# A change to a kernel

A Trainium2 kernel in raw Bass. Each change is traced through the code before it is run; then its result is given, and at the end why.

## The inputs

From the reference program:

~~~python
kernel_name = 'mk_hybrid_d1_jaxref_r4_53d7ef'
~~~

The reference program's inputs, by name, type and shape:

~~~text
L0_attn_a_X: float32 [2, 2048, 256]
L0_attn_a_ln1_w: float32 [2, 256]
L0_attn_a_ln1_b: float32 [2, 256]
L0_attn_a_ln2_w: float32 [2, 256]
L0_attn_a_ln2_b: float32 [2, 256]
L0_attn_a_WQ: float32 [2, 8, 256, 32]
L0_attn_a_WK: float32 [2, 8, 256, 32]
L0_attn_a_WV: float32 [2, 8, 256, 32]
L0_attn_a_gn_w: float32 [2, 256]
L0_attn_a_gn_b: float32 [2, 256]
L0_attn_a_WG: float32 [2, 256, 256]
L0_attn_a_WO: float32 [2, 256, 256]
L0_attn_a_ffn_w1: float32 [2, 256, 1024]
L0_attn_a_ffn_b1: float32 [2, 1024]
L0_attn_a_ffn_w2: float32 [2, 1024, 256]
L0_attn_a_ffn_b2: float32 [2, 256]
L0_attn_b_Wq: float32 [256, 256]
L0_attn_b_Wk: float32 [64, 256]
L0_attn_b_Wv: float32 [64, 256]
L0_attn_b_Wo: float32 [256, 256]
L0_attn_b_q_gain: float32 [16]
L0_attn_b_pair_mix: float32 [8, 2, 2]
L0_ffn_w_up: float32 [1024, 256]
L0_ffn_w_down: float32 [256, 1024]
~~~

## The kernel

This version passes the check below. Parts that the changes do not touch are left out, as marked.

~~~python
from contextlib import ExitStack
import numpy as np
import concourse.bass as bass
from concourse import mybir
F32 = mybir.dt.float32
F32R = mybir.dt.float32r
BF16 = mybir.dt.bfloat16
ALU = mybir.AluOpType
ACT = mybir.ActivationFunctionType
AX = mybir.AxisListType
P = 128
D = 256
KD = D // P
FF = 1024
MF = FF // P
B, S = 2, 2048
L = 2
T = B * S
# ... lines 19 to 21 left out
BT = TB * P
# ... lines 23 to 29 left out
def skewed(eng, body, n, first=1, last=1):
# ... lines 31 to 36 left out
def prefetch(eng, loads, loaded):
    for tile, dram in loads:
# ... lines 39 to 41 left out
def high_half(nc, job):
    src, hi, _ = job
# ... lines 44 to 52 left out
    return isinstance(b, int) and b == NB - 1
def after_last(b):
    return isinstance(b, int) and b > NB
def at_start(idx):
# ... lines 57 to 70 stand in the diff
        work = sb("scale_work", [P, 3, TB])
        powers = sb("powers", [P, 3, TB])
        xn, xt, xt_hi, xt_lo, mv, scale = lane
        h = sb("h", [P, R, BT])
        h_hi = sb("h_hi", [P, R, BT], F32R)
        h_lo = sb("h_lo", [P, R, BT], F32R)
        if ternary:
# ... lines 78 to 82 left out
            rms = sb("rms", [P, 2, TB])
# ... lines 84 to 88 left out
        if values is not None:
            v_sums = sb("v_weight_sums", [P, KD, H])
        if make_ternary:
# ... lines 92 to 99 left out
        if first_input is not None:
# ... lines 101 to 119 left out
        scale_done = sem("scale_done")
# ... lines 121 to 147 left out
        TOTAL = NB + (next_norm is not None)
        MEASURED = TOTAL + (next_norm == "ternary")
# ... lines 150 to 166 left out
        def first_after_begun(g):
            return begun and isinstance(g, int) and g == 3
        def closing(g):
            return (out_dram is not None or window is not None) and isinstance(g, int) and g == NB + 2
        def step_of(g):
            return g - 1 if begun and g < NB else g
        def adds_late(b):
            return window is not None and final_block(b)
        def rows(b, t=0, n=1):
            if window is not None and last_block(b):
                return X[:, bass.ds(t // 2 + NT // 2 * (t % 2), n), :]
            return X[:, bass.ds(TB * (b - NB) + t if last_block(b) or after_last(b) else TB * b + t, n), :]
        def fresh(b):
            return live(b, TOTAL) and not (ready and at_start(b)) and not done(b - 1)
        def done(b):
            return begun and isinstance(b, int) and b == 0
        def to_do(b):
            return live(b, NB) and not done(b)
        def unmeasured(b):
            return live(b, MEASURED) and not (isinstance(b, int) and b < KNOWN)
        @block.sync
        def _(sp):
            prefetch(sp, loads, prefetched)
            if first_input is not None:
                def body(i):
                    for k in range(2):
                        b = 2 * i + k
                        if live(b, NB):
                            at_least(sp, added, b - 1)
                            sp.dma_start(x_in[:, k, :, :],
                                         first_input[bass.ds(b, 1), :, :].rearrange(
# ... lines 198 to 202 left out
            if out_dram is not None:
                def body(i):
                    for k in range(2):
                        b = 2 * i + k
                        sp.wait_ge(y_done, YD * (b + 1))
                        sp.dma_start(out_dram[bass.ds(b, 1), :, :].rearrange("o (t p) d -> p (o t) d", p=P),
# ... lines 209 to 214 left out
                sp.dma_start(out_dram[bass.ds(b, 1), :, :].rearrange("o (t p) d -> p (o t) d", p=P),
                             rows(b, 0, TB)).then_inc(stored[0], 16)
                b = NB - 1
                for t in range(TB):
                    sp.wait_ge(y_done, YD * b + t + 1)
                    sp.dma_start(out_dram[bass.ds(b, 1), t * P:(t + 1) * P, :].rearrange("o p d -> p (o d)"),
# ... lines 221 to 223 left out
                for t in range(TB):
                    sp.wait_ge(stored_last[t], 16)
            if loads:
# ... lines 227 to 232 stand in the diff
                nc.gpsimd.memset(ones[:, :], 1.0).then_inc(powers_set, 1)
            pool.wait_ge(powers_set, 4 if ternary else 3)
            if make_ternary:
                nc.gpsimd.memset(all_ones[:, :], 1.0).then_inc(ones_set, 1)
            if ready:
                pool.sem_inc(work_done, KNOWN * (5 if ternary else 1))
                pool.sem_inc(scale_done, KNOWN)
            if window is not None:
                nc.gpsimd.memset(window["minus_half"][:, :], -0.5)
                nc.gpsimd.memset(window["padded"][:, :, :, :, :], 0.0)
                nc.gpsimd.memset(window["kt"][:, :, :, :], 0.0)
                nc.gpsimd.memset(window["v_odd"][:, :, :, WD:SEG], 1.0)
                nc.gpsimd.memset(window["sq"][:, :, WD:WD + 1], 1e-6)
                nc.gpsimd.memset(window["v_even"][:, :, :, :], 0.0).then_inc(v_cleared, 1)
                pool.wait_ge(v_cleared, 1)
                nc.gpsimd.memset(window["v_even"][:, :, :, WD:SEG], 1.0)
            def window_gain():
                gain = window["gain"]
                pool.wait_ge(prefetched, 16 * len(loads))
                nc.gpsimd.memset(gain[:, WH:WH + WKV], 1.0)
                apart(pool, pool_waited)
                nc.gpsimd.tensor_scalar(gain[:, 0:WH], gain[:, 0:WH], WD ** -0.5, None, ALU.mult).then_inc(gain_set, 1)
            def first_head_scales():
                rms = window["rms"]
                pool.wait_ge(gain_set, 1)
                pool.wait_ge(sq_sum_done, 1)
                nc.gpsimd.tensor_tensor(rms[:, 1, :], window["sq_sum"][:, :], window["minus_half"][:, :], ALU.pow
                                        ).then_inc(head_work, 1)
                pool.wait_ge(head_work, 1)
                nc.gpsimd.tensor_tensor(rms[:, 2, :], rms[:, 1, :], window["gain"][:, :], ALU.mult).then_inc(head_scaled, 1)
            def first_values(n):
                pool.wait_ge(raw_done, n + 1)
                v_cols = window["raw"][:, n, (WH + WKV) * WD:].rearrange("p (g d) -> p g d", g=WKV)
                apart(pool, pool_waited)
                nc.gpsimd.tensor_copy(window["v_odd"][:, n, :, 0:WD], v_cols).then_inc(values_done, 1)
                pool.wait_ge(values_done, 3 * n + 1)
                apart(pool, pool_waited)
                nc.gpsimd.tensor_copy(window["v_even"][0:WIN, n, :, 0:WD], v_cols[0:WIN]).then_inc(values_done, 1)
                pool.wait_ge(values_done, 3 * n + 2)
                apart(pool, pool_waited)
                nc.gpsimd.tensor_copy(window["v_even"][WIN:P, n + 2, :, 0:WD], v_cols[WIN:P]).then_inc(values_done, 1)
                pool.wait_ge(values_done, 3 * n + 3)
            def work_before(b):
                return 5 * b if ternary else NB + 5 * (b - NB) if after_last(b) else b
            def scales(b, k):
                if ternary or next_norm == "ternary" and (last_block(b) or after_last(b)):
# ... lines 279 to 286 left out
                nc.gpsimd.tensor_tensor(scale[:, k, :], work[:, 0, :], powers[:, 0, :], ALU.pow
                                        ).then_inc(scale_done, 1)
# ... lines 289 to 307 left out
            def plain_scale(b, k):
# ... lines 309 to 314 left out
                nc.gpsimd.tensor_tensor(scale[:, k, :], work[:, 0, :], powers[:, 0, :], ALU.pow
                                        ).then_inc(scale_done, 1)
            def last_scale(b, k):
                pool.wait_ge(work_done, work_before(b) + 5)
                at_least(pool, xn_done, b - 1)
                nc.gpsimd.tensor_tensor(scale[:, k, :], work[:, 2, :], powers[:, 2, :], ALU.pow
                                        ).then_inc(scale_done, 1)
# ... lines 322 to 335 left out
            def rows_rms(b):
                pool.wait_ge(ms_done, b + 1)
                nc.gpsimd.tensor_tensor(rms[:, 0, :], ms[:, :], powers[:, 1, :], ALU.pow).then_inc(rms_work, 1)
# ... lines 339 to 341 left out
                nc.gpsimd.tensor_scalar(rms[:, 1, :], rms[:, 0, :], 1e-8, None, ALU.add).then_inc(rms_work, 1)
            def add_constants(b, i, k):
                pool.wait_ge(xn_done, b + 1)
                blk = rows(b, 0, TB)
                if first_input is not None:
# ... lines 347 to 353 left out
                for t in range(TB):
                    last = nc.gpsimd.tensor_tensor(blk[:, t, :], blk[:, t, :], out_bias[:, :], ALU.add)
                last.then_inc(added, 1)
            def body(i):
                for k in range(2):
                    g = 2 * i + k
                    b = g - 2
                    if not ternary:
                        if unmeasured(g) and not first_after_begun(g):
                            scales(g, k)
                        if begun and isinstance(g, int) and g == 2:
# ... lines 365 to 385 left out
                            add_squares(b, 4, k)
                    if window is not None and final_block(b):
                        first_values(0)
                        first_head_scales()
                    if window is not None and at_third(g):
                        window_gain()
            skewed(pool, body, N, first=3 if begun else 2, last=2)
        @block.vector
        def _(dve):
            def statistics(b, t):
                if t == 0:
                    at_least(dve, mv_done, b)
                    if window is not None and last_block(b):
                        dve.wait_ge(y_done, YD * (NB // 2 + 1))
                nc.vector.bn_stats(stats[:, t, :], rows(b, t).rearrange("p o d -> p (o d)")).then_inc(stats_done, 1)
            def aggregate(b, k):
                at_least(dve, xn_done, b - 1)
                at_least(dve, scale_done, b - 1)
# ... lines 404 to 408 left out
            def inverse_scale(b, k):
                dve.wait_ge(work_done, 5 * (b + 1))
                at_least(dve, xn_done, b - 1)
                nc.vector.reciprocal(scale[:, k, :], work[:, 2, :]).then_inc(scale_done, 1)
            def normalise(b, k):
                if ternary and unmeasured(b) and not (window is not None and last_block(b)):
                    inverse_scale(b, k)
                dve.wait_ge(scale_done, b + 1)
# ... lines 417 to 426 left out
            def input_low(b, j, k):
                dve.wait_ge(xt_read, KD * b + j + 1)
                full = tp[j][:, :] if ternary else xt[:, j, :]
# ... lines 430 to 436 left out
            def residual(b, k):
                if ternary:
                    dve.wait_ge(rms_work, 2 * b + 2)
                    nc.vector.reciprocal(inv_rms[:, k, :], rms[:, 1, :]).then_inc(inv_done, 1)
                dve.wait_ge(inv_done if ternary else added, b + 1)
                for s in range(2):
                    dve.wait_ge(y_full, 2 * b + s + 1)
                    if not ternary:
# ... lines 445 to 453 left out
            def centre_values():
                vw = values.rearrange("p k (h d) -> p k h d", h=H)
                dve.wait_ge(prefetched, 16 * len(loads))
                nc.vector.tensor_reduce(v_sums[:, :, :], vw, axis=AX.X, op=ALU.add).then_inc(v_summed, 1)
# ... lines 458 to 481 left out
            def mix_weights(step):
                wo, mix, out_hi, out_lo = window["wo"], window["mix"], window["out_hi"], window["out_lo"]
                for a in range(2):
                    if step == 0:
                        if a == 0:
                            dve.wait_ge(prefetched, 16 * len(loads))
# ... lines 488 to 494 left out
                    if step == 2:
                        dve.wait_ge(mix_whole, a + 1)
                        nc.vector.tensor_copy(out_hi[:, a, :], mixed[:, 1, a, :]).then_inc(mix_high, 1)
# ... lines 498 to 501 left out
            def first_square_sums():
                dve.wait_ge(v_cleared, 1)
                dve.wait_ge(sq_done, 1)
                nc.vector.tensor_reduce(window["sq_sum"][:, :], window["sq"][:, :, :],
                                        axis=AX.X, op=ALU.add).then_inc(sq_sum_done, 1)
# ... lines 507 to 509 left out
                nc.vector.tensor_reduce(window["sq_sum"][:, :], window["sq"][:, :, :], axis=AX.X, op=ALU.add)
            def first_rotate():
                dve.wait_ge(raw_done, 1)
                heads, hd, rot = WH + WKV, WD // 2, window["rot"]
# ... lines 514 to 522 left out
            def first_pad():
                heads, rot = WH + WKV, window["rot"]
                dve.wait_ge(rot_done, 1)
                nc.vector.tensor_tensor(rot[:, 0, :, :], rot[:, 0, :, :], rot[:, 1, :, :], ALU.add).then_inc(rot_sum_done, 1)
# ... lines 527 to 532 left out
            def for_next_stage(g, m):
# ... lines 534 to 542 left out
                if g == 3 and m < len(halves):
                    dve.wait_ge(hi_done, m + 1)
                    low_half(nc, halves[m]).then_inc(lo_done, 1)
# ... lines 546 to 605 left out
        def _(act):
# ... lines 607 to 645 left out
            def first_raw(n):
# ... lines 647 to 651 left out
                nc.scalar.activation(window["raw"][:, n, :], tp[0][:, 0:(WH + 2 * WKV) * WD], ACT.Copy).then_inc(raw_done, 1)
            def for_next_stage(g, m):
# ... lines 654 to 658 left out
                if g == 3 and m == 0 and halves:
                    act.wait_ge(prefetched, 16 * len(loads))
                    if values is not None:
                        act.wait_ge(v_centred, 1)
                if g == 3 and m < len(halves):
                    high_half(nc, halves[m]).then_inc(hi_done, 1)
                if g == 2 and m >= 4 and make_ternary:
                    if m == 4:
                        act.wait_ge(prefetched, 16 * len(loads))
# ... lines 668 to 698 left out
        def _(pe):
# ... lines 700 to 768 left out
            def transpose_sums(b):
                pe.wait_ge(sums_moved, b + 1)
                nc.tensor.transpose(sqp[:, 0:P], sq_sums[:, :], ident[:, :]).then_inc(ms_full, 1)
            def first_project(n):
# ... lines 773 to 775 left out
                qkv = window["qkv"]
                todo = [(j, x, w) for j in range(KD) for x, w in ((xt_hi, qkv[0]), (xt_hi, qkv[1]), (xt_lo, qkv[0]))]
# ... lines 778 to 787 left out
            def made_before():
                if ready:
                    pe.sem_inc(tp_full, KD * BEGUN)
                if begun:
# ... lines 792 to 794 left out
            def body(i):
                for k in range(2):
                    g = 2 * i + k
                    b = g - 2
                    for m in range(MF):
# ... lines 800 to 806 left out
                        if ternary and m == 3 and live(b - 1, NB):
# ... lines 808 to 812 left out
                        if ternary and m == 5 and live(b - 1, NB):
                            transpose_sums(b - 1)
                        if ternary and m == 7 and final_block(b):
# ... lines 816 to 818 left out
                        if window is not None and final_block(b) and m == 5:
                            first_project(0)
                        if m < 2 and to_do(b - 1):
                            down_product(b - 1, m + MF - 2, 1 - k)
# ... lines 823 to 828 stand in the diff
CPB = S // BT
def retention_tables():
    half = HD // 2
    vec = (np.arange(0, HD, 2) + 0.4 * HD) / (1.4 * HD)
# ... lines 833 to 835 left out
    up = vec[None, :] ** power
    def dup(m):
        return np.repeat(m, 2, axis=-1)
    cos = np.stack([dup(np.cos(angle) * up), dup(np.cos(angle) / up)], 1)
    sin = np.stack([dup(np.sin(angle) * up), dup(np.sin(angle) / up)], 1)
    sin[..., 0::2] *= -1.0
    rotary = np.stack([cos, sin], 1).reshape(S // P, P, 2, 2, HD).transpose(1, 0, 2, 3, 4)
# ... lines 843 to 848 left out
    own = row[:, None] // HD == row[None, :] // HD
    state = carry[:, :, None] * own[:, None, :]
    causal = (row[None, :] >= row[:, None]).astype(np.float64)
    return {k: np.ascontiguousarray(v, np.float32) for k, v in
# ... lines 853 to 864 stand in the diff
            table_set = sb("table_set", [P, 1])
        stats = sb("stats", [P, TB, 6])
        work = sb("scale_work", [P, 2, 2, TB])
        scale = sb("scale", [P, 2, 2, 2, TB])
        minus_half = sb("minus_half", [P, 2 * H])
        xn, xt, xt_hi, xt_lo, mv, next_scale = lane
# ... lines 871 to 878 left out
        gt = sb("gate", [P, 2, KD, BT])
# ... lines 880 to 892 left out
        h, h_hi, h_lo = scratch
# ... lines 894 to 914 left out
        scale_done = sem("scale_done")
# ... lines 916 to 951 left out
        NH = NT // 2
# ... lines 953 to 955 left out
        TOTAL = NB + (next_norm is not None)
        def transposed(b, j):
            return tr[0] if first is not None and at_start(b) and j == 1 else tr[1]
        def rows(i, at, t, n=1):
            if last_block(2 * i + at) or after_last(2 * i + at):
                return X[:, bass.ds(TB * (2 * i + at - NB) + t, n), :]
            return X[:, bass.ds(TB * (i + at // 2 + CPB * (at % 2)) + t, n), :]
# ... lines 963 to 965 left out
        def _(sp):
            if first is not None:
                for t in range(TB):
                    sp.dma_start(X[:, t, :], first["x"][P * t:P * (t + 1), :]).then_inc(tile_loaded[t], 16)
                prefetch(sp, first["weights"][0:1], qkv_loaded)
                prefetch(sp, first["weights"][1:2], gate_loaded)
                prefetch(sp, first["tables"][0:2], rotary_loaded)
                for b in range(1, NB):
                    at = b // 2 + CPB * (b % 2)
                    if b == 2:
                        prefetch(sp, first["weights"][2:], weights_loaded)
                        prefetch(sp, first["tables"][2:], tables_loaded)
                    sp.dma_start(X[:, TB * at:TB * (at + 1), :],
                                 first["x"][BT * at:BT * (at + 1), :].rearrange("(t p) d -> p t d", p=P)
                                 ).then_inc(x_loaded[b], 16)
                sp.wait_ge(own_lo_done, len(first["halves"]))
            prefetch(sp, loads, prefetched)
# ... lines 983 to 988 stand in the diff
            pool.wait_ge(consts_set, 3)
            if first is None:
                pool.sem_inc(eps_added, 1)
                pool.sem_inc(first_scaled, 1)
                pool.sem_inc(scale_work, 4)
                pool.sem_inc(scale_done, 2)
            def scales(b, at):
# ... lines 996 to 1016 left out
                nc.gpsimd.tensor_scalar(scale[:, par, 1, 0:kinds, :], work[:, 1, 0:kinds, :], -1.0, None, ALU.mult
                                        ).then_inc(scale_done, 1)
# ... lines 1019 to 1026 left out
            def scale_in_place(b):
# ... lines 1028 to 1037 left out
                nc.gpsimd.tensor_scalar(scale[:, b, 1, 1, :], work[:, 1, 1, :], -1.0, None, ALU.mult
                                        ).then_inc(scale_done, 1)
# ... lines 1040 to 1090 left out
        def _(dve):
            def centre_values():
                vw = first["values"].rearrange("p k (h d) -> p k h d", h=H)
                dve.wait_ge(qkv_loaded, 16)
                nc.vector.tensor_reduce(v_sums[:, :, :], vw, axis=AX.X, op=ALU.add).then_inc(v_summed, 1)
# ... lines 1096 to 1101 left out
            def own_low(j):
                dve.wait_ge(own_hi_done, j + 1)
                low_half(nc, first["halves"][j]).then_inc(own_lo_done, 1)
# ... lines 1105 to 1157 left out
            def values(n, at):
                dve.wait_ge(v_full, n + 1)
                at_least(dve, y_full, n - 1)
                nc.vector.tensor_tensor(v[:, at % 2, :, :].rearrange("p h d -> p (h d)"), vp, decay[:, :], ALU.mult
                                        ).then_inc(v_done, 1)
# ... lines 1163 to 1175 left out
            def square_sums(q):
                dve.wait_ge(sq_done, q + 1)
                at_least(dve, rstd_done, q)
                nc.vector.tensor_reduce(sums[:, 0, :], y_sq[:, :, :].rearrange("p t (h d) -> p (t h) d", h=H),
                                        axis=AX.X, op=ALU.add).then_inc(sq_sum_done, 1)
# ... lines 1181 to 1258 left out
            def body(i):
# ... lines 1260 to 1262 left out
                for k in range(U):
# ... lines 1264 to 1275 left out
                    if first is not None and at_start(n - 1):
                        dve.wait_ge(tables_loaded, 16 * (len(first["tables"]) - 2))
# ... lines 1278 to 1319 left out
        def _(act):
            def normalise(b, i, at):
                act.wait_ge(scale_done, b + 1)
# ... lines 1323 to 1334 left out
            def own_high(j):
                high_half(nc, first["halves"][j]).then_inc(own_hi_done, 1)
# ... lines 1337 to 1419 left out
            def next_high(i, k):
                if isinstance(i, int) and (i, k) in HALVES:
                    act.wait_ge(prefetched, 16 * len(loads))
                    high_half(nc, halves[HALVES[i, k]]).then_inc(hi_done, 1)
            def body(i):
# ... lines 1425 to 1427 left out
                for k in range(U):
# ... lines 1429 to 1435 left out
                    if t % 2 == 0:
# ... lines 1437 to 1450 left out
                        if t == 2 and first is not None and at_start(b):
                            act.wait_ge(scale_done, 2)
# ... lines 1453 to 1455 left out
                    else:
                        if first is not None and at_start(i) and k == TB + 1:
                            act.wait_ge(early_loaded, 16 * len(first["early"]))
# ... lines 1459 to 1477 left out
                    if at_start(i) and k == U - 1 and first is not None:
                        act.wait_ge(scale_done, 1)
                        rows_in_place(0, i, 0)
                    if first is not None and at_start(n):
                        act.wait_ge(weights_loaded, 16 * (len(first["weights"]) - 2))
                        own_high(4)
                        act.wait_ge(tables_loaded, 16 * (len(first["tables"]) - 2))
# ... lines 1485 to 1493 left out
        def _(pe):
# ... lines 1495 to 1514 left out
            def project_values(n, at):
# ... lines 1516 to 1519 left out
                three(vp, tokens(at), lambda a, j: qkv[a][:, j, 2 * D:3 * D]).then_inc(v_full, 1)
# ... lines 1521 to 1621 left out
            if first is not None:
                pe.wait_ge(early_loaded, 16 * len(first["early"]))
# ... lines 1624 to 1682 left out
            def body(i):
# ... lines 1684 to 1686 left out
                for k in range(U):
# ... lines 1688 to 1713 left out
                    if at_start(n - 1):
                        project_heads(n + 1, b, k - AHEAD + 1)
                    if live(n, NT):
                        transpose_heads(n, k)
# ... lines 1718 to 1723 stand in the diff
PAIRS = WH // WKV // 2
SEG = 32
MASKED = -1e30
def window_tables():
# ... lines 1728 to 1735 left out
    own, before = np.where(m <= n, 0.0, MASKED), np.where(m > n, 0.0, MASKED)
    none = np.full((P, WIN), MASKED)
    kinds = [np.concatenate(x, 1) for x in ((own, none), (own, before), (before, own))]
    kinds.append(np.tile(np.eye(WIN), (2, 2)))
    at = (np.arange(P) % SEG)[:, None] + SEG * np.arange(WIN // SEG)[None, :]
# ... lines 1741 to 1753 stand in the diff
        mv = sb("mean_var", [P, 2, 2])
        work = sb("work", [P, 1])
        scale = sb("scale", [P, 2, 1])
        xn = sb("xn", [P, 2, D])
        next_xn, _, lane_hi, lane_lo, next_mv, next_scale = lane
# ... lines 1759 to 1778 left out
        next_stats_done, next_mv_done, next_work_done, next_scale_done, next_xn_done, next_tp_full, next_hi_done = (
            sem(f"next_{n}") for n in ("stats_done", "mv_done", "work_done", "scale_done", "xn_done", "tp_full", "hi_done"))
# ... lines 1781 to 1783 left out
        scale_done = sem("scale_done")
# ... lines 1785 to 1829 left out
        def head_sums(n):
            return third_sums if early(n - 1) else sq_sum
        def early(n):
# ... lines 1833 to 1843 left out
        def slot(at):
            return slice(P * (at % TB), P * (at % TB + 1))
        def row(i, k, lag):
            at = k - lag
# ... lines 1848 to 1853 stand in the diff
            pool.sem_inc(scale_done, TB)
            def begin():
                pool.sem_inc(v_work, 2)
                pool.sem_inc(eps_added, TB)
# ... lines 1858 to 1879 left out
            def norm_scale(n, k):
# ... lines 1881 to 1885 left out
                nc.gpsimd.tensor_tensor(scale[:, k % 2, :], work[:, :], minus_half[:, 0:1], ALU.pow
                                        ).then_inc(scale_done, 1)
            def values(n, k):
                r = k % R
                pool.wait_ge(raw_done, n + 1)
                at_least(pool, y_full, n - 1)
                v_cols = raw[:, k % 2, NH * WD:QKV].rearrange("p (g d) -> p g d", g=WKV)
                apart(pool, pool_waited)
                nc.gpsimd.tensor_copy(v_odd[:, r, :, 0:WD], v_cols).then_inc(v_work, 1)
                pool.wait_ge(v_work, 2 * n + 1)
                apart(pool, pool_waited)
                nc.gpsimd.tensor_copy(v_even[0:WIN, r, :, 0:WD], v_cols[0:WIN]).then_inc(v_work, 1)
                pool.wait_ge(v_work, 2 * n + 2)
                apart(pool, pool_waited)
                nc.gpsimd.tensor_copy(v_even[WIN:P, (r + 2) % R, :, 0:WD], v_cols[WIN:P]).then_inc(v_done, 1)
                pool.wait_ge(v_done, n + 1)
            def head_scales(n):
                pool.wait_ge(sq_sum_done, n + 1)
                nc.gpsimd.tensor_tensor(rms[:, 1, :], head_sums(n)[:, :], minus_half[:, :], ALU.pow
# ... lines 1905 to 1907 left out
                nc.gpsimd.tensor_tensor(rms[:, 2, :], rms[:, 1, :], gain[:, :], ALU.mult).then_inc(rms_done, 1)
            def even_keys(n, k):
# ... lines 1910 to 1913 left out
                nc.gpsimd.tensor_copy(kt[:, r, 2, :], kt[:, r, 0, :])
                nc.gpsimd.tensor_copy(kt[:, (r + 2) % R, 3, :], kt[:, r, 1, :]).then_inc(kt_moved, 1)
# ... lines 1916 to 1934 left out
        def _(dve):
# ... lines 1936 to 1939 left out
            for ready in (rot_done, rot_sum_done):
                dve.sem_inc(ready, 1)
            for ready in (stats_done, mv_done, xn_done):
                dve.sem_inc(ready, TB)
            dve.sem_inc(yt_ready, C0)
            dve.sem_inc(wo_done, C0)
            def next_statistics(tiles):
                for t in tiles:
                    nc.vector.bn_stats(next_stats[:, t, :], X[:, t, :]).then_inc(next_stats_done, 1)
# ... lines 1949 to 1972 left out
            def normalise(n, i, k, lag):
                dve.wait_ge(scale_done, n + 1)
# ... lines 1975 to 1998 left out
            def square_sums(n):
# ... lines 2000 to 2002 left out
                nc.vector.tensor_reduce(head_sums(n)[:, :], sq[:, :, :],
                                        axis=AX.X, op=ALU.add).then_inc(sq_sum_done, 1)
            def raw_out(n, k):
                dve.wait_ge(sq_done, n + 1)
                at_least(dve, v_done, n - 1)
                nc.vector.tensor_copy(raw[:, k % 2, :], pj[:, 0:QKV]).then_inc(raw_done, 1)
# ... lines 2009 to 2012 left out
            def pad(n, k):
# ... lines 2014 to 2016 left out
                nc.vector.tensor_tensor(
                    padded[:, k % 2, :, :, 0:WD].rearrange("p c g d -> p (c g) d"), rot[:, 0, :, :],
                    rms[:, 2, :].unsqueeze(2).to_broadcast([P, NH, WD]), ALU.mult).then_inc(padded_done, 1)
            def row_max(n, g):
# ... lines 2021 to 2026 left out
                nc.vector.tensor_reduce(minus_top[:, g, :], sc[:, g, :].rearrange("p (c m) -> p c m", m=P),
                                        axis=AX.X, op=ALU.max, negate=True).then_inc(top_done, 1)
# ... lines 2029 to 2110 left out
        def _(act):
# ... lines 2112 to 2126 left out
            def first_even_keys():
                act.wait_ge(kt_done, 1)
                nc.scalar.activation(kt[:, 0, 2, :], kt[:, 0, 0, :], ACT.Copy)
                nc.scalar.activation(kt[:, 2 % R, 3, :], kt[:, 0, 1, :], ACT.Copy).then_inc(kt_moved, 1)
# ... lines 2131 to 2209 left out
        def _(pe):
# ... lines 2211 to 2247 left out
            def transpose_keys(n, k):
# ... lines 2249 to 2251 left out
                nc.tensor.transpose(tr[:, D:D + P], padded[:, k % 2, 2 * PAIRS, :, :].rearrange("p g d -> p (g d)"),
                                    ident[:, :]).then_inc(tk_full, 1)
# ... lines 2254 to 2329 left out
            def out_product(n):
# ... lines 2331 to 2336 left out
                three(pj[:, 0:D], lambda a, j: ys[a][:, j, :, :].rearrange("p c n -> p (c n)"),
                      lambda b, j: out_w[b][:, j, :]).then_inc(wo_full, 1)
            def body(i):
                for k in range(U):
# ... lines 2341 to 2370 left out
                    if early(n - 2):
# ... lines 2372 to 2389 left out
                    if fresh(n - 1):
                        transposes(n - 1, k - 1)
                    if six:
                        out_product(n - 6)
# ... lines 2394 to 2403 stand in the diff
            return [sb(f"{n}_{half}", shape, F32R, at) for half in ("hi", "lo")]
        def whole(t):
            return t[tuple(slice(None) for _ in t.shape)]
        X = sb("X", [P, NT, D])
        staging = sb("staging", [P, 2 * KD * FF])
        kept = {n: sb(f"c_{n}", list(d[n].shape)) for n in ("ident", "ln1", "ln2", "gn", "b1", "b2")}
        ident = kept["ident"]
# ... lines 2411 to 2414 left out
        lane = (xn, xt, xt_hi, xt_lo, sb("mean_var", [P, 2, TB, 2]), sb("scale", [P, 2, TB]))
        up_t = sb("up_ternary", [P, KD, FF], F32R)
        down_t = sb("down_ternary", [P, MF, D], F32R)
        def staged(weights):
            out_, at = [], 0
            for w in weights:
                rows, n = w.shape
                size = rows // P * n
                out_.append((staging[:, at:at + size].rearrange("p (k n) -> p k n", n=n),
# ... lines 2424 to 2426 left out
        ret_stages = [staged([d[n][layer] for n in ("wqkv", "wg", "wo")]) for layer in range(L)]
        ffn_stages = [staged([d[n][layer] for n in ("w1", "w2")]) for layer in range(L)]
        ternary_stages = staged([d["w_up"], d["w_down"]])
        win_stage, at = {}, 0
        for n in ("win_wqkv", "win_wo", "pair_mix", "q_gain", "win_rotary", "win_masks"):
            src = d[n].rearrange("(k p) n -> p k n", p=P) if n == "win_wqkv" else d[n]
# ... lines 2433 to 2435 left out
            if len(names) > 1:
                view = view.rearrange(f"p ({' '.join(names)}) -> p {' '.join(names)}",
                                      **dict(zip(names[1:], src.shape[2:])))
            win_stage[n] = (view, src)
            at += size + (WKV if n == "q_gain" else 0)
        with ExitStack() as c:
            tabs = {n: sb(n, list(d[n].shape), at=c)
                    for n in ("rotary", "decay", "group_eps", "carry", "state_decay", "causal")}
            qkv = pair("qkv", [P, KD, 3 * D], c)
            gate = pair("gate", [P, KD, D], c)
            out_w = pair("out_w", [P, KD, D], c)
            up = pair("up", [P, KD, FF], c)
            down = pair("down", [P, MF, D], c)
# ... lines 2449 to 2451 left out
            ret_halves = [[pieces(st[0], qkv, (every, every, slice(a * D, (a + 1) * D))) for a in range(3)] +
                          [pieces(st[1], gate, (every, every, every)), pieces(st[2], out_w, (every, every, every))]
                          for st in ret_stages]
            ffn_halves = [[pieces(st[0], up, (every, j, slice(a * BT, (a + 1) * BT))) for j in range(KD) for a in range(2)] +
                          [pieces(st[1], down, (every, slice(2 * m, 2 * m + 2), every)) for m in range(MF // 2)]
                          for st in ffn_stages]
            values = [st[0][0][:, :, 2 * D:3 * D] for st in ret_stages]
            early = [(whole(kept[n]), d[n]) for n in ("ident", "ln1")]
            tables = [(whole(t), d[n]) for n, t in (*tabs.items(), *kept.items()) if n not in ("ident", "ln1")]
            flat = "p k n -> p (k n)"
            make_ternary = [(st[0].rearrange(flat), whole(t).rearrange(flat))
                            for st, t in zip(ternary_stages, (up_t, down_t))]
# ... lines 2464 to 2485 stand in the diff
        gain = staging[:, gain_at:gain_at + WH + WKV]
        NH = WH + WKV
        for_window = dict(masks=sb("win_masks", [P, 2, 2, NC * PAIRS * P], BF16), ident_b=sb("win_ident_b", [P, 2, P], BF16),
                          ident_r=sb("win_ident_r", [P, P], F32R), minus_half=sb("win_minus_half", [P, NH]),
                          padded=sb("win_padded", [P, 2, NH // WKV, WKV, SEG]), kt=sb("win_kt", [P, 4, 4, WIN]),
# ... lines 2491 to 2507 stand in the diff
    def a(n):
        return get(f"L0_attn_a_{n}")
    def heads_in_columns(w):
        return w.transpose(0, 2, 1, 3).reshape(L, D, D)
# ... lines 2512 to 2516 left out
    mix = get(b + "pair_mix").reshape(WKV, PAIRS, 2, 2).transpose(1, 0, 2, 3)[:, :, None]
    return dict(
        x=a("X").reshape(T, D),
        ln1=on_partitions(a("ln1_w"), a("ln1_b")),
        ln2=on_partitions(a("ln2_w"), a("ln2_b")),
        gn=on_partitions(a("gn_w"), a("gn_b")),
        b1=a("ffn_b1").reshape(L, MF, P).transpose(2, 0, 1),
        b2=np.broadcast_to(a("ffn_b2"), (P, L, D)),
        wqkv=np.concatenate([heads_in_columns(a(n)) for n in ("WQ", "WK", "WV")], 2),
        wg=a("WG"), wo=a("WO"), w1=a("ffn_w1"), w2=a("ffn_w2"),
        w_up=get("L0_ffn_w_up").T, w_down=get("L0_ffn_w_down").T,
        win_wqkv=np.concatenate([head_rows(get(b + "Wq")), get(b + "Wk"), get(b + "Wv")], 0).T,
        win_wo=get(b + "Wo").T.reshape(WKV, PAIRS, 2, WD, D).transpose(1, 0, 3, 2, 4).reshape(P, 2, D),
        pair_mix=np.broadcast_to(mix, (PAIRS, WKV, WD, 2, 2)).reshape(P, 2, 2),
        q_gain=np.broadcast_to(get(b + "q_gain").reshape(WKV, PAIRS, 2).transpose(1, 2, 0).reshape(WH), (P, WH)),
        ident=np.eye(P, dtype=np.float32),
# ... lines 2533 to 2545 left out
~~~

## The check

Each version is built for the chip and then run in the instruction-level simulator with its race detector on. The run must end, and the outputs must be finite and agree with the reference within bounds. A version can fail by a data race, a semaphore race, a deadlock, NaN or inf, wrong values, a read of memory that it has not written, or a refusal by the build. The simulator fills memory that was never written with NaN and refuses most reads of bytes that still belong to an earlier tile.

## Change 1, to the kernel above

~~~diff
--- before.py
+++ after.py
@@ -57,14 +57,16 @@
     return isinstance(idx, int) and idx == 0
 def ffn(nc, name, X, ident, lane, *, up, down, norm=None, hidden_bias=None, out_bias=None,
         first_input=None, out_dram=None, loads=(), halves=(), values=None, make_ternary=(), window=None,
-        next_norm=None, ready=True, begun=False):
+        next_norm=None, ready=True, begun=False, retired=()):
     ternary = norm is None
     R = 4
     with ExitStack() as c:
         def sb(n, shape, dt=F32):
             return c.enter_context(nc.sbuf_tensor(f"{name}_{n}", shape, dt))
+        own_sems = []
         def sem(n):
-            return nc.alloc_semaphore(f"{name}_{n}")
+            own_sems.append(nc.alloc_semaphore(f"{name}_{n}"))
+            return own_sems[-1]
         def bank(n):
             return c.enter_context(nc.psum_tensor(f"{name}_{n}", [P, BT], F32))
         stats = sb("stats", [P, TB, 6])
@@ -227,6 +229,8 @@
                 sp.wait_ge(prefetched, 16 * len(loads))
         @block.gpsimd
         def _(pool):
+            if retired:
+                nc.clear_and_free_semaphores(retired)
             for k, e in enumerate((-0.5, 0.5, -1.0)):
                 nc.gpsimd.memset(powers[:, k, :], e).then_inc(powers_set, 1)
             if ternary:
@@ -823,6 +827,7 @@
                         if isinstance(g, int) and at_third(step_of(g)) and m == 2 and make_ternary:
                             weight_total(g)
             skewed(pe, body, N, first=3 if begun else 2, last=2)
+        return own_sems
 H, HD = 8, 32
 HG = 4
 NG = H // HG
@@ -853,12 +858,14 @@
             dict(rotary=rotary, decay=decay, group_eps=group_eps, carry=carry, state_decay=state,
                  causal=causal).items()}
 def retention(nc, name, X, ident, lane, *, qkv, gate, out_w, norm, gn, rotary, decay, group_eps, carry, state_decay,
-              causal, next_up, next_down, next_bias, scratch, loads=(), halves=(), next_norm=None, first=None):
+              causal, next_up, next_down, next_bias, scratch, loads=(), halves=(), next_norm=None, first=None, retired=()):
     with ExitStack() as c:
         def sb(n, shape, dt=F32):
             return c.enter_context(nc.sbuf_tensor(f"{name}_{n}", shape, dt))
+        own_sems = []
         def sem(n):
-            return nc.alloc_semaphore(f"{name}_{n}")
+            own_sems.append(nc.alloc_semaphore(f"{name}_{n}"))
+            return own_sems[-1]
         HT = 2 * P
         if first is not None:
             v_sums = sb("v_weight_sums", [P, KD, H])
@@ -983,6 +990,8 @@
             sp.wait_ge(prefetched, 16 * len(loads))
         @block.gpsimd
         def _(pool):
+            if retired:
+                nc.clear_and_free_semaphores(retired)
             nc.gpsimd.memset(minus_half[:, :], -0.5).then_inc(consts_set, 1)
             nc.gpsimd.memset(state[:, :, :, :, :], 0.0).then_inc(consts_set, 1)
             nc.gpsimd.memset(own_state[:, :, :, :], 0.0).then_inc(consts_set, 1)
@@ -1718,6 +1727,7 @@
                     if live(n - 2, NT):
                         transpose_back(n - 2, k - 2)
             skewed(pe, body, N, first=2, last=2)
+        return own_sems
 WH, WKV, WD = 16, 4, 16
 WIN = 64
 NC = P // WIN
@@ -1741,13 +1751,15 @@
     mask = np.stack([kind[at] for kind in kinds], 1)
     return {"win_rotary": np.ascontiguousarray(tab, np.float32), "win_masks": mask.astype(np.float32)}
 def window_attention(nc, name, X, ident, lane, *, qkv, out_w, gain, win_rotary, masks, ident_b, ident_r, minus_half,
-                     padded, kt, v_odd, v_even, raw, sq, sq_sum, rms, rot):
+                     padded, kt, v_odd, v_even, raw, sq, sq_sum, rms, rot, retired=()):
     R = 4
     with ExitStack() as c:
         def sb(n, shape, dt=F32):
             return c.enter_context(nc.sbuf_tensor(f"{name}_{n}", shape, dt))
+        own_sems = []
         def sem(n):
-            return nc.alloc_semaphore(f"{name}_{n}")
+            own_sems.append(nc.alloc_semaphore(f"{name}_{n}"))
+            return own_sems[-1]
         NH = WH + WKV
         QKV = (WH + 2 * WKV) * WD
         stats = sb("stats", [P, 2, 6])
@@ -1848,6 +1860,8 @@
             return bass.ds((U // 2) * i + at // 2 + (NT // 2) * (at % 2), 1)
         @block.gpsimd
         def _(pool):
+            if retired:
+                nc.clear_and_free_semaphores(retired)
             pool.sem_inc(rms_work, 1)
             pool.sem_inc(rms_done, 1)
             pool.sem_inc(v_done, 1)
@@ -2394,10 +2408,11 @@
                     if past:
                         transpose_back(n - 5)
             skewed(pe, body, N, first=2, last=2)
+        return own_sems
 def hybrid_block(nc, d, out):
     x_blocks = d["x"].rearrange("(b q) d -> b q d", q=BT)
     out_blocks = out.rearrange("(b q) d -> b q d", q=BT)
-    with ExitStack() as ctx:
+    with nc.cleanup_on_exit(), ExitStack() as ctx:
         def sb(n, shape, dt=F32, at=ctx):
             return at.enter_context(nc.sbuf_tensor(n, shape, dt))
         def pair(n, shape, at):
@@ -2464,22 +2479,22 @@
             for_hidden = (staging[:, 0:4 * BT].rearrange("p (r n) -> p r n", n=BT),
                           up_t[:, :, :].rearrange("p k (r n) -> p (k r) n", n=BT),
                           down_t[:, :, :].rearrange("p (r m) n -> p r (m n)", r=4))
+            used = ()
             for layer in range(L):
                 last = layer == L - 1
-                with nc.cleanup_on_exit():
-                    retention(nc, f"ret{layer}", X, ident, lane, qkv=qkv, gate=gate, out_w=out_w,
-                              norm=kept["ln1"][:, layer], gn=kept["gn"][:, layer], loads=ffn_stages[layer],
-                              halves=ffn_halves[layer], next_norm=kept["ln2"][:, layer],
-                              next_up=up, next_down=down, next_bias=kept["b1"][:, layer], scratch=for_hidden,
-                              first=None if layer else dict(x=d["x"], early=early, weights=ret_stages[0], tables=tables,
-                                                            halves=ret_halves[0], values=values[0]), **tabs)
-                    ffn(nc, f"ffn{layer}", X, ident, lane, up=up, down=down, norm=kept["ln2"][:, layer],
-                        hidden_bias=kept["b1"][:, layer], out_bias=kept["b2"][:, layer],
-                        first_input=x_blocks if last else None,
-                        loads=ternary_stages if last else ret_stages[layer + 1],
-                        halves=() if last else ret_halves[layer + 1], values=None if last else values[layer + 1],
-                        make_ternary=make_ternary if last else (),
-                        next_norm="ternary" if last else kept["ln1"][:, layer + 1], begun=True)
+                used = retention(nc, f"ret{layer}", X, ident, lane, qkv=qkv, gate=gate, out_w=out_w,
+                          norm=kept["ln1"][:, layer], gn=kept["gn"][:, layer], loads=ffn_stages[layer],
+                          halves=ffn_halves[layer], next_norm=kept["ln2"][:, layer],
+                          next_up=up, next_down=down, next_bias=kept["b1"][:, layer], scratch=for_hidden,
+                          retired=used, first=None if layer else dict(x=d["x"], early=early, weights=ret_stages[0], tables=tables,
+                                                        halves=ret_halves[0], values=values[0]), **tabs)
+                used = ffn(nc, f"ffn{layer}", X, ident, lane, retired=used, up=up, down=down, norm=kept["ln2"][:, layer],
+                    hidden_bias=kept["b1"][:, layer], out_bias=kept["b2"][:, layer],
+                    first_input=x_blocks if last else None,
+                    loads=ternary_stages if last else ret_stages[layer + 1],
+                    halves=() if last else ret_halves[layer + 1], values=None if last else values[layer + 1],
+                    make_ternary=make_ternary if last else (),
+                    next_norm="ternary" if last else kept["ln1"][:, layer + 1], begun=True)
         win_qkv = pair("win_qkv", [P, KD, (WH + 2 * WKV) * WD], ctx)
         win_out = pair("win_out", [P, 2, D], ctx)
         gain_at = sum(int(np.prod(win_stage[n][1].shape[1:])) for n in ("win_wqkv", "win_wo", "pair_mix"))
@@ -2491,17 +2506,15 @@
                           v_odd=sb("win_v_odd", [P, 4, WKV, SEG]), v_even=sb("win_v_even", [P, 4, WKV, SEG]),
                           raw=sb("win_raw", [P, 2, (WH + 2 * WKV) * WD]), sq=sb("win_sq", [P, NH, WD + 1]),
                           sq_sum=sb("win_sq_sum", [P, NH]), rms=sb("win_rms", [P, 3, NH]), rot=sb("win_rot", [P, 2, NH, WD]))
-        with nc.cleanup_on_exit():
-            ffn(nc, "ternary_ffn0", X, ident, lane, up=(up_t,), down=(down_t,), loads=list(win_stage.values()),
-                halves=[(win_stage["win_wqkv"][0][:, j, :], win_qkv[0][:, j, :], win_qkv[1][:, j, :]) for j in range(KD)],
-                window=dict(wo=win_stage["win_wo"][0], mix=win_stage["pair_mix"][0], out_hi=win_out[0],
-                            out_lo=win_out[1], gain=gain, win_masks=win_stage["win_masks"][0], qkv=win_qkv,
-                            rotary=win_stage["win_rotary"][0], **for_window),
-                next_norm="window")
-            window_attention(nc, "wa", X, ident, lane, qkv=win_qkv, out_w=win_out, gain=gain,
-                             win_rotary=win_stage["win_rotary"][0], **for_window)
-        with nc.cleanup_on_exit():
-            ffn(nc, "ternary_ffn1", X, ident, lane, up=(up_t,), down=(down_t,), out_dram=out_blocks)
+        used = ffn(nc, "ternary_ffn0", X, ident, lane, retired=used, up=(up_t,), down=(down_t,), loads=list(win_stage.values()),
+            halves=[(win_stage["win_wqkv"][0][:, j, :], win_qkv[0][:, j, :], win_qkv[1][:, j, :]) for j in range(KD)],
+            window=dict(wo=win_stage["win_wo"][0], mix=win_stage["pair_mix"][0], out_hi=win_out[0],
+                        out_lo=win_out[1], gain=gain, win_masks=win_stage["win_masks"][0], qkv=win_qkv,
+                        rotary=win_stage["win_rotary"][0], **for_window),
+            next_norm="window")
+        used = window_attention(nc, "wa", X, ident, lane, retired=used, qkv=win_qkv, out_w=win_out, gain=gain,
+                         win_rotary=win_stage["win_rotary"][0], **for_window)
+        ffn(nc, "ternary_ffn1", X, ident, lane, retired=used, up=(up_t,), down=(down_t,), out_dram=out_blocks)
 def lay_out(i):
     def get(n):
         return np.asarray(i[n])
~~~

### Trace

1. The hunks in order.
 - `ffn`: new parameter `retired=()`; `sem` appends to `own_sems` and returns the same handle.
 - `ffn` Pool body: `nc.clear_and_free_semaphores(retired)` before the `powers` memsets.
 - `ffn` end: `return own_sems`.
 - `retention`: the same three edits, the clear before the `minus_half` memset.
 - `window_attention`: the same three, the clear before `pool.sem_inc(rms_work, 1)`.
 - `hybrid_block`: one outer `nc.cleanup_on_exit()`; the inner ones (one per layer, one around `ternary_ffn0` plus `wa`, one around `ternary_ffn1`) are removed. `used` is threaded through the calls.
 - No SBUF or PSUM tensor, shape, index, wait value or engine operand changes.

2. The chain of handles. The calls are:
 - ret0 with `used=()`, returning S0;
 - ffn0 with retired S0, returning S1;
 - ret1 with S1, returning S2;
 - ffn1 with S2, returning S3;
 - ternary_ffn0 with S3, returning S4;
 - wa with S4, returning S5;
 - ternary_ffn1 with S5, its own list S6 discarded.
 In ret0, `if retired:` is false, so nothing is emitted. Each list is handed over once; no list is cleared twice by these calls. S6 is left to the outer cleanup.

3. Does a stage clear a semaphore that it uses itself? In ffn0, every `sem(...)` call, such as `scale_done = sem("scale_done")`, is traced before `@block.gpsimd`. At that time S0 is still allocated, so S1 has other numbers than S0. The Pool body then clears S0 and frees it. The increments that open a stage, for example `pool.sem_inc(work_done, KNOWN * ...)` in ffn or `dve.sem_inc(ready, TB)` in wa, go to the stage's own semaphores, which its clear does not touch. Closed by the allocation order.

4. Reuse of numbers. ret1 may take the numbers of S0. The clear of S0 is the first Pool work in ffn0's block; ret1's increments, such as `pool.sem_inc(eps_added, 1)`, `sem_inc(scale_work, 4)`, `sem_inc(scale_done, 2)`, come in a later block. If a boundary between blocks holds all engines, the clear precedes them and the new count starts from zero: `scale_done` is 2, as intended. The same distance of one whole stage separates S1's clear (in ret1) from ffn1's possible use, and so on to ternary_ffn1, which may take S4's numbers, cleared in wa. What remains is the boundary itself.

5. Does the boundary between two blocks order the engines? The `nc.Block` line is left out. The printed text bears on it: before the change ret0 and ffn0 shared one `cleanup_on_exit`, so nothing but the block end separated them. ffn0 has `begun=True` and ready=True, and its `made_before` does `pe.sem_inc(tp_full, KD * BEGUN)`: TensorE raises the count itself and goes on to data that ScalarE and VectorE wrote in ret0, with no wait on any semaphore of ret0. Similarly `pool.sem_inc(work_done, ...)` and `pool.sem_inc(scale_done, KNOWN)` declare the lane's scale ready. Under a race detector these hold only if the block end waits for all engines' work. wa after ternary_ffn0 does the same: `dve.sem_inc(xn_done...)`, and `pool.sem_inc(v_done, 1)` for values that the previous stage made. So the boundary is a barrier with completed work, for memory at least.

6. Is the clear then ordered after the last waits on the retired list? Take `prefetched` of ret0: SP's last action is `sp.wait_ge(prefetched, 16 * len(loads))`, ScalarE waits on it in `next_high`. Both lie in ret0's block, before the boundary; Pool's clear is after it. A middle case, `hi_done` of ffn0 waited by VectorE's `low_half` at g == 3: also before the boundary into ret1. In the last case, wa's `scale_done` is waited by VectorE in `normalise`, and ternary_ffn1's Pool clears it after the boundary. No wait stands beside a clear.

7. Increments still in flight at the clear would be a second form. Engine increments fire on completion of an instruction, as the Trainium skill's page on PSUM states, and a sequencer-only barrier would not cover them; a drain does. Step 5 shows the boundary must cover completed writes of the engines. The DMAs of this kernel, issued by SP and ScalarE, are not covered by an engine drain, so their semaphores are listed:
 - ret0: `tile_loaded`, `x_loaded[b]`, `qkv_loaded`, `gate_loaded`, `rotary_loaded`, `weights_loaded`, `tables_loaded`, `early_loaded`, `prefetched`. Printed waits: `qkv_loaded` 16, `weights_loaded` 16·(len−2), `tables_loaded` 16·(len−2), `early_loaded` 16·len, `prefetched` in full. The consumers of the tile, `x_loaded`, gate and rotary semaphores are in left-out lines, but their data is computed on in this very stage.
 - ffn: `prefetched` is waited in full by SP. The `x_in` loads of ffn1 are read by `add_constants` in the same stage.
 - ternary_ffn1: `stored` and `stored_last` are not retired by a next stage; SP waits `stored_last[t]` for 16, and the outer cleanup follows.
 The Trainium skill's DMA page says only the full 16 means everything landed, for both generators; the printed waits use full multiples.

8. Removed blocks. Three new places have lost an inner cleanup: ffn0→ret1, ffn1→ternary_ffn0, wa→ternary_ffn1. Anything that relied on the extra synchronisation? SBUF of ffn0 (`h`, `h_hi`, `stats`) may be overlaid by ret1's own tensors. Those accesses are engine work before the block boundary, of the same kind as ret0→ffn0, which already had no cleanup. `staging`: ffn0 loads `ret_stages[1]` and SP waits for it; ret1 then loads `ffn_stages[1]`. In ret1 `prefetch(sp, loads, prefetched)` overwrites staging that ffn0's `high_half` and `low_half` read; those reads ended before the boundary. ffn1→ternary_ffn0 loads `win_stage` into staging that `make_ternary` read in ffn1: again before the boundary.

9. Count of semaphores. The former peak was two stages: ret+ffn or ternary_ffn0+wa. Now also two: at allocation of stage n+1 only stage n is live, stage n−1 having been freed in stage n's Pool body. New pairs are ffn0+ret1 (same functions as before; ret1 has no `first` loads of its own), ffn1+ternary_ffn0 and wa+ternary_ffn1. The lists are in left-out lines, so no total can be formed; 256 exist, and ffn+ffn should not exceed ret+ffn by much.

10. Legality of the call. `nc.clear_and_free_semaphores` is traced inside a Pool body, as `nc.gpsimd.memset` is. Whether the outer cleanup accepts semaphores that were freed within it is builder behaviour not printed. `return own_sems` stands within `with ExitStack() as c`, so the block and tensors close normally on return.

11. PSUM and data values: no bank, flag or operand is altered; the dynamic loops start after the clear, which therefore runs once per stage.

12. Weighing. The riskiest new access is Pool's clear at the head of each stage against late waits or increments of the stage before. It is closed by the block boundary that `pe.sem_inc(tp_full, KD * BEGUN)` already depends on, and by SP's `sp.wait_ge(prefetched, 16 * len(loads))`. A semaphore race is the residual danger, then a refusal by the build. The forecast is that the version passes.

Verdict before the run: it passes the check (chance of passing: 80 in 100).

### Result

The version failed with a data race.

~~~text
RaceCondition: Single-core race (core 0)
WRITE(ternary_ffn0_h_sq) without proper synchronization with prior op READ(ffn1_powers) which is Pool instruction #393, but this WRITE is only synchronized with Pool instructions through #392.
Prior Instruction I-10814 :  PL TensorTensor wait:S[ffn1_xn_done]>=8 out=[dt.float32@scale_set+4:[[8, 128], [1, 4]]] in=[dt.float32@ffn1_scale_work_set+8:[[12, 128], [1, 4]], dt.float32@ffn1_powers_set+8:[[12, 128], [1, 4]]] op=AluOpType.pow  update:S[ffn1_scale_done]++1
Current Instruction I-13756 : ACT Activation wait:S[ternary_ffn0_h_read]>=2 out=[dt.float32@ternary_ffn0_h_sq_set+512:[[5120, 128], [1, 512]]] in=[dt.float32@ternary_ffn0_h_set+512:[[2048, 128], [1, 512]], 0, 1, 0] func=ActivationFunctionType.Square  update:S[ternary_ffn0_act_sq]++1
~~~

## Trying a fix

Steps 5 and 12 of the trace took the block boundary as completed work; the message shows that for Pool it is not. ScalarE's write of `ternary_ffn0_h_sq` is ordered only after Pool #392, while #393 may still read `ffn1_powers`, likely on reused bytes. #393 is a `pow` that matches `last_scale`. Its wait `ffn1_xn_done` >= 8 is, likely, `b - 1`, so b is 9. `MEASURED = TOTAL + (next_norm == "ternary")` adds this block beyond `TOTAL`; `normalise` belongs to the next stage, so likely no wait in ffn1 counts this last `scale_done`. The removed inner `cleanup_on_exit` had supplied the missing wait. The repair makes Pool wait for its own final increment before the block ends: `scale_done` reaches b + 1, hence `MEASURED`. This also completes it before `clear_and_free_semaphores`. No other printed stage sets this additional scale in `ffn`; the corresponding lines of wa are left out.

~~~diff
--- before.py
+++ after.py
@@ -395,4 +395,6 @@
                         window_gain()
             skewed(pool, body, N, first=3 if begun else 2, last=2)
+            if next_norm == "ternary":
+                pool.wait_ge(scale_done, MEASURED)
         @block.vector
         def _(dve):
~~~

The wait counts the last `scale_done`, so Pool enters the boundary with #393 completed and ScalarE's write follows it. `normalise` waits for b + 1, which supports `MEASURED` as the final count; too high a count would deadlock. The larger risk is wa to ternary_ffn1, another boundary that lost its cleanup: an unwaited last instruction on a left-out line could now show as a second race. That makes passing only somewhat likelier than failing. Chance of passing: 57 in 100.

The patched version passed the check.

The run bears out the count of `MEASURED`, a guess at left-out lines: the wait is met and the race is gone; the patched version was not run on a chip. The patch cures the fault and keeps every line of the change. It gives up only Pool's early arrival at ffn1's block end. "had supplied the missing wait" is likely, not shown: no run isolates the removed cleanup. The printed code shows no other place to mend.

## Why change 1 failed

The deciding rule is that a block end with `no_gpsimd_drain=True`, as here, does not by itself prove that Pool's last instruction has completed. The message gives it: ScalarE's write is ordered only after Pool's instructions through #392, the one just before the stage's extra scale, #393. Here a Pool result that only the next stage uses therefore needs a wait on its completion or an explicit drain before the block ends. Before the change, the `cleanup_on_exit` between ffn1 and ternary_ffn0 likely protected these lines.

The Trainium skill's PSUM page says that a sequencer-only instruction waits only until earlier instructions are dispatched, not until they complete, so the hazard is real in principle. The reported write comes late, after `h_read` reaches 2, so harm from this pair is unclear; a chip was not run.

The trace in hindsight. Step 5 went wrong. It inferred from `pe.sem_inc(tp_full, KD * BEGUN)` in the passing code that the block end covers completed work of every engine. Such declarations also hold if each stage's last results are waited on inside the stage, and that alternative was not tested.

Step 7 built on it, although it had cited that a sequencer-only barrier does not cover increments in flight. Step 8 asked the right question, but settled the reuse of a stage's own tensors only for ffn0→ret1, by likeness to ret0→ffn0. For ffn1→ternary_ffn0 it looked only at `staging` and leaned on the boundary again, so `powers` and the last Pool read of it were never examined.

Counting `scale_done` against `TOTAL` and `MEASURED` would have pointed to the gap, though the calls that decide it are in left-out lines. The next stage only declares that scale ready with `pool.sem_inc(scale_done, KNOWN)`, on a semaphore of its own.

Step 6 looked only at waits. The same unwaited increment, on a semaphore that the next stage clears, belonged in step 7, which listed only the DMA semaphores. Step 12 repeated the error: it weighed only the clear as the risky access, closed it by the same boundary, and did not name a data race on reused tensor bytes among the dangers left.

To carry over. When a cleanup between two stages is removed, list each engine's last instruction and every DMA in the earlier stage, and find a wait or a drain that covers the completion of each. Do not take a block end with `no_gpsimd_drain=True` as proof of completion of Pool's last instruction when the bytes such an instruction reads, the result it writes or its semaphore are used again in the next stage.
